# A change to a kernel

A Trainium2 kernel in raw Bass. Each change is traced through the code before it is run; then its result is given, and at the end why.

## The inputs

From the reference program:

~~~python
kernel_name = 'mk_adaln_ffn_d1_seqx_r4_e15d12'
~~~

The reference program's inputs, by name, type and shape:

~~~text
x: float32 [64, 64, 1024]
cond_128: float32 [64, 128]
L0_cond_W0: float32 [128, 128]
L0_cond_b0: float32 [128]
L0_cond_W1: float32 [128, 128]
L0_cond_b1: float32 [128]
L0_cond_W2: float32 [128, 8]
L0_cond_b2: float32 [8]
L0_cond_weight: float32 [8, 64, 64, 1]
L0_cond_bias_k: float32 [8, 64]
L0_ffn_W: float32 [1024, 1024]
L0_ffn_b: float32 [1024]
L0_ffn_A: float32 [64, 1024]
L0_ffn_B: float32 [1024, 64]
L0_ffn_gate_w: float32 [4, 1024]
L0_ffn_gate_b: float32 [4]
~~~

## The kernel

This version passes the check below. Parts that the changes do not touch are left out, as marked.

~~~python
from contextlib import ExitStack
import concourse.bass as bass
from concourse import mybir
F32 = mybir.dt.float32
F32R = mybir.dt.float32r
ALU = mybir.AluOpType
ACT = mybir.ActivationFunctionType
AX_X = mybir.AxisListType.X
P = 128
BANK = 512
RANKS = (8, 16, 32, 64)
A11, A12, A22, S1, S2, S3, S4, A21 = range(8)
XL_PLACE = {S2: 0, S3: 1, S4: 2, S1: 3, A11: 4, A12: 5, A22: 6}
B11, B21, B22, T1, T3, T2, T4, B12 = range(8)
R11, R12, R22, R21 = range(4)
RAW_OF = {B11: R11, B12: R12, B22: R22, B21: R21}
T_OF = {R11: T1, R12: T3, R22: T2, R21: T4}
Z11, Z22, Z12, Z21 = range(1, 5)
PIECES = 8
P1, P6, P2, P5, P7, P3, P4 = range(1, 8)
MADE = {Z12: 1, Z22: 2, Z11: 3, Z21: 4}
SU2, SV, S22, S12, S21 = range(1, 6)
# ... lines 23 to 26 left out
def adaln_ffn(nc, x, xt, layer0, layer12, b2, kernels, kernel_rows, bias_k, w0, w1, b, bt, gate_b, out):
    NB, C, H = x.shape
# ... lines 29 to 33 left out
    T = NB * C // P
    PAIRS = T // 2
    KH = H // P // 2
    RE = R + E
    HALF = (O + RE) // 2
    W = (w0.shape[4], w1.shape[4])
    HB = KH * P
    ROW_BH, ROW_BL, ROW_GH, ROW_GL, ROWS = 64, 65, 66, 68, 69
    SUM_TILE, SUM_ROWS = 3, 32
    FIRST = 2
    EARLY = 2
    HALVES, GROUPS = 2, 4
    K_ROWS = HALVES * GROUPS * K
    KHALF = C * C // HALVES
    KCH = KHALF // BANK
    KC = K * C * C // P
    assert P == 2 * C and HID == P and NB == C and PAIRS == 16 and KH == 4 and KCH == 4 and K_ROWS == C
    assert sum(W) == HALF and W[0] % 2 == W[1] % 2 == 0 and HALF + W[1] + W[0] - RE == O
# ... lines 52 to 57 stand in the diff
            return ctx.enter_context(nc.sbuf_tensor(name, shape, dt))
        def sem(name):
            return ctx.enter_context(nc.semaphore(name))
# ... lines 61 to 67 left out
        at_sums = at_wl[1] + 7 * block_bytes[1]
        sum_bytes = (W[1] * 4 + 31) // 32 * 32
        arena_bytes = at_sums + 3 * sum_bytes
        arena = sb("arena", [P, arena_bytes // 4])
        def place(name, shape, dt, offset):
            return nc.alloc_sbuf_tensor_at(name, shape, dt, offset=base + offset)
# ... lines 74 to 83 left out
        bt_raw = place("bt_raw", [P, O], F32, at_xh + S2 * x_bytes + block_bytes[1])
        k_rows = place("k_rows", [P, KHALF], F32R, at_wh[1] + T1 * block_bytes[1])
# ... lines 86 to 92 stand in the diff
        assert 2 * x_bytes <= block_bytes[0] and block_bytes[1] + O * 4 <= 6 * x_bytes
        assert KHALF * 4 <= 2 * block_bytes[1] and KC <= W[1]
        xin = sb("xin", [P, 4, H])
# ... lines 96 to 103 stand in the diff
        b_raw, b_h, b_l = (csx[b_rows, n * P:(n + 1) * P] for n in range(3))
# ... lines 105 to 111 left out
        bias = sb("bias", [P, 2, RE])
# ... lines 113 to 120 stand in the diff
        u = sb("u", [P, 2, RE])
# ... lines 122 to 124 left out
        ut_hl = sb("ut_hl", [P, 2 * P], F32R)
        ut_h1 = sb("ut_h1", [P, 2 * P], F32R)
# ... lines 127 to 138 left out
        attt = sb("attt", [K, 2, T])
# ... lines 140 to 146 left out
        g_aggw = nc.dram_tensor("g_aggw", [NB, C, C], F32, kind="Internal").ap()
        p_p = ctx.enter_context(nc.psum_tensor("p_p", [P, 4, BANK], F32))
        p_o = ctx.enter_context(nc.psum_tensor("p_o", [P, 4, BANK], F32))
        pa, pb, pc, pd = (p_p[:, n, :] for n in range(4))
# ... lines 151 to 154 left out
        ps_attt = ps_cond[0:K, 0:NB]
        ps_aggb = ps_cond[:, NB:NB + T]
        ps_attp = ps_cond[:, P:P + EARLY * K]
# ... lines 158 to 165 stand in the diff
                {Z11: slice(0, W[1]), Z21: slice(0, W[1]), Z12: slice(HALF, HALF + W[1]), Z22: slice(HALF, HALF + W[1])}]
        SUM_BLOCKS = ((1, (B11, B21)), (0, (B11, B21)), (1, (B12, B22)), (0, (B12, B22)))
        SUM_COLS = (COLS[1][Z11], COLS[0][Z11], COLS[1][Z12], COLS[0][Z12])
        U0 = W[0] - RE
        s_ident = sem("s_ident")
        s_clear = sem("s_clear")
# ... lines 172 to 182 left out
        s_raw_first_in = sem("s_raw_first_in")
# ... lines 184 to 189 stand in the diff
        s_sm = sem("s_sm")
# ... lines 191 to 194 left out
        s_attt = sem("s_attt")
# ... lines 196 to 200 left out
        s_k_rows = sem("s_k_rows")
        s_aggw_mm = sem("s_aggw_mm")
        s_aggw_ev = sem("s_aggw_ev")
        s_aggw_stored = sem("s_aggw_stored")
        s_aggw_in = sem("s_aggw_in")
        s_prod = sem("s_prod")
        s_aggw = sem("s_aggw")
        s_w0h = sem("s_w0h")
        s_wh = sem("s_wh")
        s_wl = sem("s_wl")
        s_tsum = [sem(f"s_tsum{r}") for r in range(2)]
# ... lines 212 to 219 left out
        s_cs_lo = sem("s_cs_lo")
        s_cs_u = sem("s_cs_u")
        s_colsum = sem("s_colsum")
        s_b_hi = sem("s_b_hi")
        s_b_lo = sem("s_b_lo")
        s_b_stored = sem("s_b_stored")
# ... lines 226 to 233 stand in the diff
        s_ah = sem("s_ah")
# ... lines 235 to 237 left out
        s_sl = sem("s_sl")
# ... lines 239 to 246 stand in the diff
        s_chain = sem("s_chain")
# ... lines 248 to 250 left out
        s_lora = sem("s_lora")
        s_y = sem("s_y")
        CHAIN = 3
        block = ctx.enter_context(nc.Block())
        def count(i, j, per, plus):
            return i * (2 * per) + (j * per + plus)
        def is_pair(i, j, n):
            return isinstance(i, int) and 2 * i + j == n
        def termwise(p, r):
            return p == 0 or (r == 0 and p <= TERMWISE)
        def early(i, j, r):
            return isinstance(i, int) and termwise(2 * i + j, r)
        def rounds_before(i, j, r, short, long):
            if isinstance(i, int):
                return sum(short if termwise(p, q) else long
                           for p in range(2 * i + j + 1) for q in range(2) if p < 2 * i + j or q < r)
            off = sum(short if termwise(p, q) else long for p in range(4) for q in range(2)) - 8 * long
            return count(i, j, 2 * long, off + r * long)
        def product(i, j, r, n):
            return rounds_before(i, j, r, 4, 7) + n
        def total(i, j, r, n):
# ... lines 272 to 281 stand in the diff
            return 2 if n == A22 and not early(i, j, 0) else 1
# ... lines 283 to 300 left out
        def _(sp):
# ... lines 302 to 340 left out
            def sum_rows(n):
                cols, src = SUM_COLS[n], slice(n * SUM_ROWS, n * SUM_ROWS + 1)
                wide, done = slice(0, cols.stop - cols.start), s_rows[SUM_BLOCKS[n][0]]
                for row in (ROW_GH, ROW_GL):
# ... lines 345 to 352 stand in the diff
                    row = (h * GROUPS + g) * K
# ... lines 354 to 372 left out
            for n in range(KCH):
                sp.wait_ge(s_aggw_ev, n + 1)
                for h in range(HALVES):
                    at = h * KHALF + n * BANK
# ... lines 377 to 379 left out
            mixing_weights(0, 1)
# ... lines 381 to 387 stand in the diff
                    sp.wait_ge(s_al, a_count(i, j, A22))
# ... lines 389 to 394 left out
                if not last:
                    mixing_weights(i, j + 1)
# ... lines 397 to 402 stand in the diff
            for r in range(2):
# ... lines 404 to 413 stand in the diff
# ... lines 414 to 420 left out
# ... lines 421 to 432 stand in the diff
                nc.gpsimd.tensor_tensor(bias[:, :, :], colsum[:, :].unsqueeze(1).broadcast_to([P, 2, RE]),
                                        aggb[:, i * 2 + j, :].unsqueeze(2).broadcast_to([P, 2, RE]),
                                        ALU.mult).then_inc(s_bias_u, 1)
                pool.wait_ge(s_bias_u, count(i, j, 1, 1))
# ... lines 437 to 450 left out
        def _(act):
# ... lines 452 to 466 left out
            def column_sums():
                act.wait_ge(s_cs_mm, 1)
                u_row = slice(SUM_TILE * SUM_ROWS, SUM_TILE * SUM_ROWS + 1)
                nc.scalar.activation(cs_u, ps_sums[u_row, U0:W[0]], ACT.Copy).then_inc(s_cs_u, 1)
                nc.scalar.activation(cs_h.bitcast(F32R), ps_sums, ACT.Copy).then_inc(s_cs_hi, 1)
# ... lines 472 to 474 left out
            def a_hi(i, j, n):
# ... lines 476 to 486 left out
                nc.scalar.activation(dst, raw[:, t, h * HB:(h + 1) * HB], ACT.Copy).then_inc(s_ah, a_step(i, j, n))
            def s_hi(i, j, n):
                act.wait_ge(s_ssum, s_count(i, j, {S1: 1, S2: 2, S3: 3, S4: 4}[n]))
# ... lines 490 to 515 stand in the diff
                    act.wait_ge(s_sum, total(i, j, r, 0))
                nc.scalar.activation(su[:, 0:W[r]], pa[:, 0:W[r]], ACT.Copy).then_inc(s_snap, 1)
            def u_transposed(i, j):
                act.wait_ge(s_ut, count(i, j, 1, 1))
                if not is_pair(i, j, 0):
                    act.wait_ge(s_lora, count(i, j, PIECES, 0))
                src = (pa if is_pair(i, j, 0) else pb)[:, 0:2 * P]
# ... lines 523 to 543 left out
            nc.scalar.activation(xh[:, A22, :], raw[:, 1, HB:H], ACT.Copy).then_inc(s_x1h, 1)
            w_hi(4)
# ... lines 546 to 565 stand in the diff
# ... lines 566 to 568 left out
# ... lines 569 to 576 stand in the diff
            mixing_evict(1)
# ... lines 578 to 613 stand in the diff
                    s_hi(i, j, S4)
# ... lines 615 to 621 stand in the diff
                if not last:
# ... lines 623 to 638 stand in the diff
# ... lines 639 to 646 left out
            def t_sum(r, n, first, second):
                for h in range(2):
                    ks = slice(2 * h, 2 * h + 2)
                    nc.vector.tensor_tensor(w_raw[r][:, n, ks, :], w_raw[r][:, first, ks, :], w_raw[r][:, second, ks, :],
                                            ALU.subtract).then_inc(s_tsum[r], 1)
            def t_lo(r, n):
                dve.wait_ge(s_tsum[r], {R11: 6, R12: 4, R22: 8, R21: 8}[n])
                for h in range(2):
                    ks = slice(2 * h, 2 * h + 2)
                    dve.wait_ge(s_th[r], 2 * T_LOWS[r].index(n) + h + 1)
                    nc.vector.tensor_tensor(wl[r][:, T_OF[n], ks, :], w_raw[r][:, n, ks, :],
                                            wh[r][:, T_OF[n], ks, :].bitcast(F32), ALU.subtract).then_inc(s_tl[r], 1)
            def column_sums():
                dve.wait_ge(s_cs_hi, 1)
                nc.vector.tensor_tensor(cs_l.bitcast(F32R), ps_sums, cs_h, ALU.subtract).then_inc(s_cs_lo, 1)
            def a_lo(i, j, n):
                t, h = (0 if n in (A11, A12) else 1), (0 if n in (A11, A21) else 1)
                dve.wait_ge(s_ah, a_count(i, j, n) - 4)
                hi, lo = (a21h[:, :], a21l[:, :]) if n == A21 else (xh[:, n, :], xl[:, XL_PLACE[n], :])
                nc.vector.tensor_tensor(lo, raw[:, t, h * HB:(h + 1) * HB], hi.bitcast(F32),
                                        ALU.subtract).then_inc(s_al, a_step(i, j, n))
# ... lines 668 to 680 left out
            def s_lo(i, j, n):
                dve.wait_ge(s_ssum, s_count(i, j, {S1: 2, S2: 4, S3: 3, S4: 4}[n]))
                dve.wait_ge(s_sh, s_count(i, j, S_ORDER.index(n) + 1))
                nc.vector.tensor_tensor(xl[:, XL_PLACE[n], :], s_raw[:, XL_PLACE[n], :], xh[:, n, :].bitcast(F32),
                                        ALU.subtract).then_inc(s_sl, 1)
            def mixing_weights(t):
                if t >= 1:
                    dve.wait_ge(s_aggw, t)
# ... lines 689 to 718 stand in the diff
                cols = COLS[r][n]
                dve.wait_ge(s_lora, piece(i, j, r, n))
                dve.wait_ge(s_x_in[slot], i * 16 + 16 * (j // 2 + 1))
                nc.vector.tensor_tensor(xin[:, slot, cols], p_o[:, OBANK[n], 0:cols.stop - cols.start],
                                        xin[:, slot, cols], ALU.add).then_inc(s_y, 1)
# ... lines 724 to 730 stand in the diff
                    dve.wait_ge(s_ut, count(i, j, 1, 0))
                nc.vector.tensor_copy(usplit[:, :, 0, :].bitcast(F32R), u[:, :, 0:R])
                for e in range(E):
                    last = nc.vector.reduce_max(pmax[:, :, e:e + 1], u[:, :, R:R + e + 1], AX_X)
# ... lines 735 to 803 left out
            for h in range(HALVES):
# ... lines 805 to 814 stand in the diff
# ... lines 815 to 817 left out
            nc.vector.tensor_tensor(aggbt_l[:, :], ps_aggbt, aggbt_h[:, :].bitcast(F32), ALU.subtract).then_inc(s_aggbt, 1)
            dve.wait_ge(s_attp, 1)
            dve.wait_ge(s_kern_in, 16 * 2)
# ... lines 821 to 833 stand in the diff
            nc.vector.tensor_tensor(b_l.bitcast(F32R), b_raw, b_h, ALU.subtract).then_inc(s_b_lo, 1)
            w_lo(12)
            column_sums()
# ... lines 837 to 849 stand in the diff
            a_lo(0, 1, A11)
            for n in (Z11, Z22, Z12, Z21):
                residual(0, 0, 0, n)
            a_lo(0, 1, A12)
# ... lines 854 to 861 stand in the diff
                one = is_pair(i, j, 1)
# ... lines 863 to 967 stand in the diff
        def _(pe):
            def term(o, n, r, w, kk, start, stop, passes=range(3)):
                cols = slice(kk * P, (kk + 1) * P)
                a_hi, a_lo = (a21h[:, cols], a21l[:, cols]) if n == A21 else (xh[:, n, cols], xl[:, XL_PLACE[n], cols])
                hi, lo = w_hi_place(r, w)[:, kk, :], w_lo_place(r, w)[:, kk, :]
                for p in passes:
                    a, m = ((a_hi, hi), (a_lo, hi), (a_hi, lo))[p]
# ... lines 975 to 995 stand in the diff
                for t in range(2):
# ... lines 997 to 1012 stand in the diff
                                     ones_r[:, :].unsqueeze(1).broadcast_to([P, BANK // P, P]), start=True, stop=True)
            pe.wait_ge(s_clear, 1)
# ... lines 1015 to 1101 left out
            first_unit(0, 0, 0, 2)
# ... lines 1103 to 1162 stand in the diff
                def low_difference(n):
                    if first:
# ... lines 1165 to 1185 stand in the diff
                low_difference(R11)
                end(unit(pc, S1, r, T1, True, True))
                if r == 1:
                    pe.wait_ge(s_sum, total(i, j, r, SU2))
                    transpose_u(i, j)
# ... lines 1191 to 1215 stand in the diff
# ... lines 1216 to 1218 left out
# ... lines 1219 to 1236 stand in the diff
# ... lines 1237 to 1239 left out
    shape = inputs["x"].shape
    tiles, chunks = shape[0] * shape[1] // P, shape[2] // P
# ... lines 1242 to 1244 left out
# ... lines 1245 to 1252 stand in the diff
# ... lines 1253 to 1272 left out
~~~

## The check

Each version is built for the chip and then run in the instruction-level simulator with its race detector on. The run must end, and the outputs must be finite and agree with the reference within bounds. A version can fail by a data race, a semaphore race, a deadlock, NaN or inf, wrong values, a read of memory that it has not written, or a refusal by the build. The simulator fills memory that was never written with NaN and refuses most reads of bytes that still belong to an earlier tile.

## Change 1, to the kernel above

~~~diff
--- before.py
+++ after.py
@@ -52,6 +52,7 @@
     assert len(RANKS) == E and RANKS[-1] == R == C and 2 * T <= P
     x_t = x.rearrange("(t b) c h -> t (b c) h", b=2)
     out_t = out.rearrange("(t b) c h -> t (b c) h", b=2)
+    out_b = out.rearrange("(t b) c h -> t b c h", b=2)
     w_in = (w0, w1)
     with ExitStack() as ctx:
         def sb(name, shape, dt=F32):
@@ -86,7 +87,6 @@
         aggw_all = place("aggw_all", [P, KHALF], F32, at_wh[1] + T1 * block_bytes[1])
         su = place("su", [P, W[1]], F32, at_sums)
         sv = place("sv", [P, W[1]], F32, at_sums + sum_bytes)
-        sx = place("sx", [P, W[1]], F32, at_sums + 2 * sum_bytes)
         kern_s = place("kern_s", [P, KC], F32, at_sums)
         kern_h = place("kern_h", [P, KC], F32R, at_sums + KC * 4)
         kern_l = place("kern_l", [P, KC], F32R, at_sums + 2 * KC * 4)
@@ -96,8 +96,7 @@
         raw = sb("raw", [P, 2, H])
         bt_h = sb("bt_h", [P, O], F32R)
         bt_l = sb("bt_l", [P, O], F32R)
-        zh = sb("zh", [P, 2, W[1]], F32R)
-        zl = sb("zl", [P, 2, W[1]], F32R)
+        z = sb("z", [P, 4, W[1]])
         ident = sb("ident", [P, P])
         csx = sb("csx", [P, O])
         b_rows = slice(96, 96 + O // P)
@@ -113,8 +112,7 @@
         kern = sb("kern", [P, C, K])
         attp = sb("attp", [P, EARLY, K])
         prod = sb("prod", [P, C, K])
-        aggw = sb("aggw", [P, 2, C])
-        bd = sb("bd", [P, 2, 2, P], F32R)
+        aggw = sb("aggw", [P, 2, 2, C])
         att_hl = sb("att_hl", [NB, K_ROWS])
         att_rows = sb("att_rows", [P, HALVES * NB], F32R)
         gbias = sb("gbias", [P, RE])
@@ -158,8 +156,8 @@
         ps_rows = ps_cond[0:K_ROWS, 2 * P:2 * P + NB]
         ps_aggbt = ps_cond[0:T, 3 * P:4 * P]
         ps_aggw = [(pb, pa)[n % 2] for n in range(KCH)]
-        ps_sums = p_o[:, 3, 0:W[1]]
-        ps_sum_u = pc[:, 0:RE]
+        ps_sums = pc[:, 0:W[1]]
+        ps_sum_u = pd[:, 0:RE]
         TILE = {Z11: 0, Z22: 1, Z12: 0, Z21: 1}
         OBANK = {Z11: 0, Z12: 1, Z22: 2, Z21: 3}
         COLS = [{Z11: slice(W[1], HALF), Z21: slice(W[1], HALF), Z12: slice(HALF + W[1], O), Z22: slice(HALF + W[1], O)},
@@ -184,6 +182,7 @@
         s_raw_rest_in = sem("s_raw_rest_in")
         s_raw_a21_in = sem("s_raw_a21_in")
         s_stored = [sem(f"s_stored{i}") for i in range(4)]
+        s_stored_half = [sem(f"s_stored_half{i}") for i in range(2)]
         s_cond_mm = sem("s_cond_mm")
         s_rows_mm = sem("s_rows_mm")
         s_gelu = sem("s_gelu")
@@ -226,8 +225,6 @@
         s_brow_in = sem("s_brow_in")
         s_bt_hi = sem("s_bt_hi")
         s_bt_lo = sem("s_bt_lo")
-        s_bdh = sem("s_bdh")
-        s_bdl = sem("s_bdl")
         s_x_first = sem("s_x_first")
         s_x0h = sem("s_x0h")
         s_x1h = sem("s_x1h")
@@ -239,8 +236,7 @@
         s_z = sem("s_z")
         s_snap = sem("s_snap")
         s_sum = sem("s_sum")
-        s_zh = sem("s_zh")
-        s_zl = sem("s_zl")
+        s_zev = sem("s_zev")
         s_mix = sem("s_mix")
         s_bias_u = sem("s_bias_u")
         s_ubias = sem("s_ubias")
@@ -272,10 +268,10 @@
             return rounds_before(i, j, r, 0, 5) + n
         def piece(i, j, r, n):
             return count(i, j, PIECES, 4 * r + n)
-        def made(i, j, r, n):
-            return piece(i, j, r, MADE[n] if is_pair(i, j, 0) and r == 0 else n)
-        def z_place(i, j, r, n):
-            return (made(0, 0, 0, n) if is_pair(i, j, 0) and r == 0 else n) % 2 ^ 1
+        def evicted(i, j, r, n):
+            return rounds_before(i, j, r, 4, 1) + (MADE[n] if is_pair(i, j, 0) and r == 0 else n)
+        def events(i, j, r):
+            return count(i, j, 2, r + 1)
         def a_count(i, j, n):
             return count(i, j, 4, {A11: 1, A12: 2, A21: 3, A22: 4}[n])
         def a_step(i, j, n):
@@ -345,8 +341,9 @@
                     sp.dma_start(bt_l[row:row + 1, cols].bitcast(F32), cs_h[src, wide]).then_inc(done, 16)
                 sp.dma_start(bt_l[ROW_GH + 1:ROW_GH + 2, cols].bitcast(F32), cs_l[src, wide]).then_inc(done, 16)
             def mixing_weights(i, j):
-                sp.wait_ge(s_bdl, count(i, j, 2, 0))
-                sp.dma_start(aggw[:, :, :], g_aggw_pair[i * 2 + j]).then_inc(s_aggw_in, 16)
+                if not is_pair(i, j, 1):
+                    sp.wait_ge(s_mix, events(i, j - 2, 1))
+                sp.dma_start(aggw[:, j % 2, :, :], g_aggw_pair[i * 2 + j]).then_inc(s_aggw_in, 16)
             sp.wait_ge(s_k_stored, 16 * 2)
             for h in range(HALVES):
                 for g, n in enumerate((0, 1, 0, 0)):
@@ -381,7 +378,12 @@
             def store(i, j, t):
                 slot = 2 * (j % 2) + t
                 sp.wait_ge(s_y, piece(i, j, 1, (Z12, Z21)[t]))
-                sp.dma_start(out_t[i * 4 + (2 * j + t)], xin[:, slot, :]).then_inc(s_stored[slot], 16)
+                if t == 0:
+                    sp.dma_start(out_t[i * 4 + 2 * j], xin[:, slot, :]).then_inc(s_stored[slot], 16)
+                else:
+                    tile = i * 4 + (2 * j + 1)
+                    sp.dma_start(out_b[tile][1], xin[0:C, slot, :]).then_inc(s_stored[slot], 16)
+                    sp.dma_start(out_b[tile][0], xin[C:P, slot, :]).then_inc(s_stored_half[slot // 2], 16)
             def step(i, j):
                 last = is_pair(i, j, PAIRS - 1)
                 if not last:
@@ -397,6 +399,8 @@
                     for t in range(2):
                         slot = 2 * ((j + 1) % 2) + t
                         sp.wait_ge(s_stored[slot], i * 16 + 16 * ((j - 1) // 2 + 1))
+                        if t == 1:
+                            sp.wait_ge(s_stored_half[slot // 2], i * 16 + 16 * ((j - 1) // 2 + 1))
                         sp.dma_start(xin[:, slot, :], x_t[i * 4 + (2 * (j + 1) + t)]).then_inc(s_x_in[slot], 16)
             run(sp, step)
             end = (PAIRS // 2 - 1, 1)
@@ -404,10 +408,17 @@
                 for n in (Z11, Z22, Z12, Z21):
                     slot, cols = 2 + TILE[n], COLS[r][n]
                     sp.wait_ge(s_y, piece(*end, r, n))
-                    sp.dma_start(out_t[T - 2 + TILE[n]][:, cols], xin[:, slot, cols]).then_inc(s_stored[slot], 16)
+                    if TILE[n] == 0:
+                        sp.dma_start(out_t[T - 2][:, cols], xin[:, slot, cols]).then_inc(s_stored[slot], 16)
+                    else:
+                        sp.dma_start(out_b[T - 1][1][:, cols], xin[0:C, slot, cols]).then_inc(s_stored[slot], 16)
+                        if (r, n) != (1, Z21):
+                            sp.dma_start(out_b[T - 1][0][:, cols], xin[C:P, slot, cols]).then_inc(s_stored_half[1], 16)
             for slot in range(2):
                 sp.wait_ge(s_stored[slot], 16 * PAIRS // 2)
                 sp.wait_ge(s_stored[2 + slot], 16 * (PAIRS // 2 + 3))
+            sp.wait_ge(s_stored_half[0], 16 * PAIRS // 2)
+            sp.wait_ge(s_stored_half[1], 16 * (PAIRS // 2 + 3))
         @block.gpsimd
         def _(pool):
             nc.gpsimd.memset(ones_r[:, :].bitcast(F32), 1.0).then_inc(s_clear, 1)
@@ -421,12 +432,11 @@
             nc.gpsimd.memset(gbias[:, :], 0.0).then_inc(s_clear, 1)
             nc.gpsimd.memset(att_hl[:, :], 0.0).then_inc(s_clear, 1)
             nc.gpsimd.memset(att_rows[:, :].bitcast(F32), 0.0).then_inc(s_clear, 1)
-            nc.gpsimd.memset(bd[:, :, :, :].bitcast(F32), 0.0).then_inc(s_clear, 1)
+            pool.wait_ge(s_clear, 4)
+            nc.gpsimd.memset(ut_h1[ROW_BH:ROW_GH, :].bitcast(F32), 1.0).then_inc(s_clear, 1)
             pool.wait_ge(s_clear, 5)
-            nc.gpsimd.memset(ut_h1[ROW_BH:ROW_GH, :].bitcast(F32), 1.0).then_inc(s_clear, 1)
+            nc.gpsimd.memset(k_rows[K_ROWS:P, :].bitcast(F32), 0.0).then_inc(s_clear, 1)
             pool.wait_ge(s_clear, 6)
-            nc.gpsimd.memset(k_rows[K_ROWS:P, :].bitcast(F32), 0.0).then_inc(s_clear, 1)
-            pool.wait_ge(s_clear, 7)
             def u_bias(i, j):
                 if not is_pair(i, j, 0):
                     pool.wait_ge(s_ubias, count(i, j, 1, 0))
@@ -490,26 +500,12 @@
                 if not is_pair(i, j, 1):
                     act.wait_ge(s_z, product(i, j - 1, 1, {S1: P5, S2: P6, S3: P7, S4: P3}[n]))
                 nc.scalar.activation(xh[:, n, :], s_raw[:, XL_PLACE[n], :], ACT.Copy).then_inc(s_sh, 1)
-            def bd_hi(i, j, t):
-                if is_pair(i, j, 0):
-                    act.wait_ge(s_aggw, t + 1)
-                else:
-                    act.wait_ge(s_aggw_in, count(i, j, 16, 0))
-                if not is_pair(i, j, 0):
-                    act.wait_ge(s_mix, piece(i, j - 1, 1, (Z12, Z21)[t]))
-                nc.scalar.activation(bd[0:C, t, 0, 0:C], aggw[0:C, t, :], ACT.Copy)
-                nc.scalar.activation(bd[C:P, t, 0, C:P], aggw[C:P, t, :], ACT.Copy).then_inc(s_bdh, 1)
-            def z_hi(i, j, r, n):
-                if early(i, j, r) or n == Z11:
-                    act.wait_ge(s_z, product(i, j, r, made(0, 0, 0, n) if is_pair(i, j, 0) and r == 0
-                                             else n if early(i, j, r) else P2))
-                    src = {Z11: pa, Z22: pb, Z12: pc, Z21: pd}[n][:, 0:W[r]]
-                else:
-                    act.wait_ge(s_sum, total(i, j, r, {Z22: S22, Z12: S12, Z21: S21}[n]))
-                    src = {Z22: sv, Z12: sx, Z21: sv}[n][:, 0:W[r]]
-                if not (is_pair(i, j, 0) and r == 0 and MADE[n] <= 2):
-                    act.wait_ge(s_mix, made(i, j, r, n) - 2)
-                nc.scalar.activation(zh[:, z_place(i, j, r, n), 0:W[r]], src, ACT.Copy).then_inc(s_zh, 1)
+            def z_evict(i, j, r, n):
+                act.wait_ge(s_z, product(i, j, r, MADE[n] if is_pair(i, j, 0) and r == 0 else n if early(i, j, r) else P2))
+                if not (is_pair(i, j, 0) and r == 0):
+                    act.wait_ge(s_mix, events(i, j, r - 1))
+                src = {Z11: pa, Z22: pb, Z12: pc, Z21: pd}[n][:, 0:W[r]]
+                nc.scalar.activation(z[:, n - 1, 0:W[r]], src, ACT.Copy).then_inc(s_zev, 1)
             def snapshot(i, j, r):
                 act.wait_ge(s_z, product(i, j, r, P1))
                 if not is_pair(i, j, 1):
@@ -546,20 +542,17 @@
             w_hi(5)
             act.wait_ge(s_kern_s_in, 16)
             nc.scalar.activation(kern_h[:, :], kern_s[:, :], ACT.Copy).then_inc(s_kern_hl, 1)
-            z_hi(0, 0, 0, Z12)
+            z_evict(0, 0, 0, Z12)
             w_hi(6)
             w_hi(7)
-            z_hi(0, 0, 0, Z22)
+            z_evict(0, 0, 0, Z22)
             w_hi(8)
             w_hi(9)
-            act.wait_ge(s_clear, 5)
-            bd_hi(0, 0, 0)
             w_hi(10)
-            bd_hi(0, 0, 1)
             w_hi(11)
-            z_hi(0, 0, 0, Z11)
-            z_hi(0, 0, 0, Z21)
+            z_evict(0, 0, 0, Z11)
             w_hi(12)
+            z_evict(0, 0, 0, Z21)
             w_hi(13)
             act.wait_ge(s_brow_in, 16)
             nc.scalar.activation(b_h.bitcast(F32R), b_raw, ACT.Copy).then_inc(s_b_hi, 1)
@@ -569,8 +562,8 @@
             nc.scalar.activation(bt_h[:, :], bt_raw[:, :], ACT.Copy).then_inc(s_bt_hi, 1)
             column_sums()
             column_sums_of_u()
-            z_hi(0, 0, 1, Z11)
-            z_hi(0, 0, 1, Z22)
+            z_evict(0, 0, 1, Z11)
+            z_evict(0, 0, 1, Z22)
             u_transposed(0, 0)
             a_hi(0, 1, A11)
             mixing_evict(0)
@@ -578,36 +571,36 @@
             mixing_evict(2)
             mixing_evict(3)
             a_hi(0, 1, A12)
-            z_hi(0, 0, 1, Z12)
+            z_evict(0, 0, 1, Z12)
             def step(i, j):
                 last = is_pair(i, j, PAIRS - 1)
                 one = is_pair(i, j, 1)
                 two = is_pair(i, j, TERMWISE)
+                if one:
+                    z_evict(i, j - 1, 1, Z21)
                 if early(i, j, 0):
                     a_hi(i, j, A21)
                 a_hi(i, j, A22)
-                z_hi(i, j - 1, 1, Z21)
-                if not early(i, j, 0):
-                    snapshot(i, j, 0)
                 if one:
                     t_hi(1, R22)
-                bd_hi(i, j, 0)
-                if not one:
+                else:
+                    if not two:
+                        snapshot(i, j, 0)
                     s_hi(i, j, S1)
                     s_hi(i, j, S3)
-                bd_hi(i, j, 1)
-                if not one:
                     s_hi(i, j, S4)
-                z_hi(i, j, 0, Z11)
+                z_evict(i, j, 0, Z11)
                 if one:
                     act.wait_ge(s_aggw_stored, 16 * HALVES * KCH)
                     t_hi(1, R11)
                     s_hi(i, j, S2)
-                z_hi(i, j, 0, Z22)
+                if early(i, j, 0):
+                    z_evict(i, j, 0, Z22)
                 if one:
                     s_hi(i, j, S1)
                     t_hi(1, R12)
-                z_hi(i, j, 0, Z12)
+                if early(i, j, 0):
+                    z_evict(i, j, 0, Z12)
                 if one:
                     s_hi(i, j, S3)
                     t_hi(1, R21)
@@ -615,7 +608,8 @@
                 if two:
                     t_hi(0, R22)
                     t_hi(0, R12)
-                z_hi(i, j, 0, Z21)
+                if early(i, j, 0):
+                    z_evict(i, j, 0, Z21)
                 if two:
                     t_hi(0, R21)
                 snapshot(i, j, 1)
@@ -623,16 +617,15 @@
                     a_hi(i, j + 1, A11)
                 if two:
                     t_hi(0, R11)
-                z_hi(i, j, 1, Z11)
+                z_evict(i, j, 1, Z11)
                 if not last:
                     a_hi(i, j + 1, A12)
                 u_transposed(i, j)
-                z_hi(i, j, 1, Z22)
                 if not last:
                     s_hi(i, j + 1, S2)
-                z_hi(i, j, 1, Z12)
             run(act, step)
-            z_hi(PAIRS // 2 - 1, 1, 1, Z21)
+            act.wait_ge(s_y, piece(PAIRS // 2 - 1, 1, 1, Z21))
+            act.dma_start(out_b[T - 1][0][:, COLS[1][Z21]], xin[C:P, 3, COLS[1][Z21]]).then_inc(s_stored_half[1], 16)
         @block.vector
         def _(dve):
             def w_lo(m):
@@ -689,30 +682,17 @@
                 nc.vector.tensor_tensor(prod[:, :, :], kern[:, :, :],
                                         attp[:, t, :].unsqueeze(1).broadcast_to([P, C, K]), ALU.mult).then_inc(s_prod, 1)
                 dve.wait_ge(s_prod, t + 1)
-                nc.vector.reduce_sum(aggw[:, t, :], prod[:, :, :], AX_X).then_inc(s_aggw, 1)
-            def bd_lo(i, j, t):
-                dve.wait_ge(s_bdh, count(i, j, 2, t + 1))
-                for h in (slice(0, C), slice(C, P)):
-                    last = nc.vector.tensor_tensor(bd[h, t, 1, h], aggw[h, t, :], bd[h, t, 0, h].bitcast(F32),
-                                                   ALU.subtract)
-                last.then_inc(s_bdl, 1)
-            def z_lo(i, j, r, n):
-                dve.wait_ge(s_zh, made(i, j, r, n))
-                if early(i, j, r) or n == Z11:
-                    src = {Z11: pa, Z22: pb, Z12: pc, Z21: pd}[n]
-                else:
-                    src = {Z22: sv, Z12: sx, Z21: sv}[n]
-                at = z_place(i, j, r, n)
-                nc.vector.tensor_tensor(zl[:, at, 0:W[r]], src[:, 0:W[r]], zh[:, at, 0:W[r]].bitcast(F32),
-                                        ALU.subtract).then_inc(s_zl, 1)
+                nc.vector.reduce_sum(aggw[:, 0, t, :], prod[:, :, :], AX_X).then_inc(s_aggw, 1)
             def add(i, j, r, n):
                 dve.wait_ge(s_z, product(i, j, r, {SU2: P6, SV: P5, S22: P7, S12: P3, S21: P4}[n]))
                 if n == SU2:
                     dve.wait_ge(s_snap, rounds_before(i, j, r, 0, 1) + 1)
                 else:
                     dve.wait_ge(s_sum, total(i, j, r, n - 1))
-                to, of, bank = {SU2: (su, su, pb), SV: (sv, su, pc), S22: (sv, sv, pd),
-                                S12: (sx, su, pc), S21: (sv, su, pd)}[n]
+                if n in (S22, S12, S21):
+                    dve.wait_ge(s_mix, events(i, j, r - 1))
+                to, of, bank = {SU2: (su, su, pb), SV: (sv, su, pc), S22: (z[:, Z22 - 1, :], sv, pd),
+                                S12: (z[:, Z12 - 1, :], su, pc), S21: (z[:, Z21 - 1, :], su, pd)}[n]
                 nc.vector.tensor_tensor(to[:, 0:W[r]], bank[:, 0:W[r]], of[:, 0:W[r]], ALU.add).then_inc(s_sum, 1)
             def residual(i, j, r, n):
                 slot = 2 * (j % 2) + TILE[n]
@@ -724,7 +704,7 @@
             def route(i, j):
                 done = count(i, j, CHAIN, 0)
                 dve.wait_ge(s_ubias, count(i, j, 1, 1))
-                dve.wait_ge(s_mix, max(made(0, 0, 0, n) for n in (Z22, Z12)) if is_pair(i, j, 0) else piece(i, j, 0, Z12))
+                dve.wait_ge(s_mix, events(i, j, 0))
                 nc.vector.tensor_tensor(u[:, :, :], p_o[:, 1:3, U0:W[0]], ubias[:, :, :], ALU.add).then_inc(s_chain, 1)
                 dve.wait_ge(s_chain, done + 1)
                 if not is_pair(i, j, 0):
@@ -805,10 +785,13 @@
                 rows = slice(h * GROUPS * K, (h + 1) * GROUPS * K)
                 last = nc.vector.tensor_copy(att_rows[rows, h * NB:(h + 1) * NB], ps_rows[rows, :])
             last.then_inc(s_att_rows, 1)
-            nc.vector.tensor_copy(attt[:, :, :], ps_attt.rearrange("k (t d) -> k d t", d=2)).then_inc(s_attt, 1)
+            att_to = attt[:, :, :].rearrange("k d (p t) -> k d t p", t=2)
+            att_of = ps_attt.rearrange("k (p t d) -> k d t p", t=2, d=2)
+            nc.vector.tensor_copy(att_to[:, :, 0, :], att_of[:, :, 0, :])
+            nc.vector.tensor_copy(att_to[:, 0, 1, :], att_of[:, 1, 1, :])
+            nc.vector.tensor_copy(att_to[:, 1, 1, :], att_of[:, 0, 1, :]).then_inc(s_attt, 1)
             dve.wait_ge(s_kern_hl, 1)
             nc.vector.tensor_tensor(kern_l[:, :], kern_s[:, :], kern_h[:, :].bitcast(F32), ALU.subtract).then_inc(s_kern_hl, 1)
-            z_lo(0, 0, 0, Z12)
             w_lo(6)
             dve.wait_ge(s_cond_mm, 4)
             nc.vector.tensor_copy(attp[:, :, :].rearrange("p t k -> p (t k)"), ps_attp).then_inc(s_attp, 1)
@@ -821,13 +804,8 @@
             w_lo(7)
             mixing_weights(0)
             mixing_weights(1)
-            bd_lo(0, 0, 0)
-            z_lo(0, 0, 0, Z22)
-            bd_lo(0, 0, 1)
             w_lo(8)
-            z_lo(0, 0, 0, Z11)
             w_lo(9)
-            z_lo(0, 0, 0, Z21)
             w_lo(10)
             w_lo(11)
             dve.wait_ge(s_b_hi, 1)
@@ -837,13 +815,11 @@
             for m in range(13, 16):
                 w_lo(m)
             route(0, 0)
-            z_lo(0, 0, 1, Z11)
             dve.wait_ge(s_bt_hi, 1)
             nc.vector.tensor_tensor(bt_l[0:R, :], bt_raw[0:R, :], bt_h[0:R, :].bitcast(F32),
                                     ALU.subtract).then_inc(s_bt_lo, 1)
             dve.wait_ge(s_wl, 16)
             t_sum(1, R11, R12, R11)
-            z_lo(0, 0, 1, Z22)
             t_sum(1, R12, R22, R12)
             dve.wait_ge(s_tsum[1], 4)
             t_sum(1, R22, R22, R11)
@@ -854,8 +830,6 @@
             dve.wait_ge(s_tsum[1], 6)
             t_sum(1, R21, R21, R22)
             x_sum(0, 1, S1)
-            residual(0, 0, 1, Z11)
-            z_lo(0, 0, 1, Z12)
             x_sum(0, 1, S2)
             def step(i, j):
                 last = is_pair(i, j, PAIRS - 1)
@@ -863,105 +837,72 @@
                 two = is_pair(i, j, TERMWISE)
                 if not one:
                     add(i, j - 1, 1, S21)
-                residual(i, j - 1, 1, Z22)
                 if early(i, j, 0):
                     a_lo(i, j, A21)
-                z_lo(i, j - 1, 1, Z21)
                 a_lo(i, j, A22)
                 if one:
                     x_sum(i, j, S3)
                     x_sum(i, j, S4)
-                    residual(i, j - 1, 1, Z12)
                     t_lo(1, R22)
-                    residual(i, j - 1, 1, Z21)
-                bd_lo(i, j, 0)
-                if not one:
-                    residual(i, j - 1, 1, Z12)
-                if not early(i, j, 0):
-                    add(i, j, 0, SU2)
-                if not one and not two:
+                else:
                     s_lo(i, j, S1)
-                if two:
-                    t_sum(0, R11, R12, R11)
-                bd_lo(i, j, 1)
-                if two:
-                    z_lo(i, j, 0, Z11)
-                if not one:
-                    residual(i, j - 1, 1, Z21)
-                if two:
-                    t_sum(0, R12, R22, R12)
-                elif not one:
-                    s_lo(i, j, S3)
-                if not two:
-                    z_lo(i, j, 0, Z11)
+                for n in (Z11, Z22, Z12, Z21):
+                    residual(i, j - 1, 1, n)
                 if one:
                     t_lo(1, R11)
                     s_lo(i, j, S2)
-                elif two:
-                    dve.wait_ge(s_tsum[0], 4)
-                    t_sum(0, R22, R22, R11)
-                else:
-                    s_lo(i, j, S4)
-                if not early(i, j, 0):
-                    add(i, j, 0, SV)
-                    add(i, j, 0, S22)
-                z_lo(i, j, 0, Z22)
-                if two:
-                    dve.wait_ge(s_tsum[0], 6)
-                    t_sum(0, R21, R21, R22)
-                if one:
                     s_lo(i, j, S1)
                     t_lo(1, R12)
-                if not early(i, j, 0):
-                    add(i, j, 0, S12)
-                z_lo(i, j, 0, Z12)
-                if two:
-                    s_lo(i, j, S1)
-                    t_lo(0, R22)
-                    t_lo(0, R12)
-                    s_lo(i, j, S3)
-                if one:
                     s_lo(i, j, S3)
                     t_lo(1, R21)
                     s_lo(i, j, S4)
-                if not early(i, j, 0):
-                    add(i, j, 0, S21)
-                z_lo(i, j, 0, Z21)
+                elif two:
+                    t_sum(0, R11, R12, R11)
+                    t_sum(0, R12, R22, R12)
+                    dve.wait_ge(s_tsum[0], 4)
+                    t_sum(0, R22, R22, R11)
+                    s_lo(i, j, S3)
+                    dve.wait_ge(s_tsum[0], 6)
+                    t_sum(0, R21, R21, R22)
+                    s_lo(i, j, S4)
+                    t_lo(0, R22)
+                    t_lo(0, R12)
+                else:
+                    add(i, j, 0, SU2)
+                    s_lo(i, j, S3)
+                    s_lo(i, j, S4)
+                    for n in (SV, S22, S12, S21):
+                        add(i, j, 0, n)
+                if not last:
+                    a_lo(i, j + 1, A11)
                 route(i, j)
                 add(i, j, 1, SU2)
                 if two:
                     t_lo(0, R21)
-                    s_lo(i, j, S4)
                     t_lo(0, R11)
-                if not last:
-                    a_lo(i, j + 1, A11)
-                z_lo(i, j, 1, Z11)
                 if not last:
                     a_lo(i, j + 1, A12)
                 add(i, j, 1, SV)
                 if not last:
                     x_sum(i, j + 1, S1)
+                    x_sum(i, j + 1, S2)
                 add(i, j, 1, S22)
                 residual(i, j, 0, Z11)
-                z_lo(i, j, 1, Z22)
+                residual(i, j, 0, Z22)
                 if not last:
-                    x_sum(i, j + 1, S2)
                     x_sum(i, j + 1, S3)
-                residual(i, j, 0, Z22)
-                add(i, j, 1, S12)
                 residual(i, j, 0, Z12)
                 residual(i, j, 0, Z21)
-                z_lo(i, j, 1, Z12)
+                add(i, j, 1, S12)
                 if not last:
                     x_sum(i, j + 1, S4)
-                residual(i, j, 1, Z11)
-                if not last:
                     s_lo(i, j + 1, S2)
+                else:
+                    residual(i, j, 1, Z11)
+                    residual(i, j, 1, Z22)
             run(dve, step)
             end = (PAIRS // 2 - 1, 1)
             add(*end, 1, S21)
-            residual(*end, 1, Z22)
-            z_lo(*end, 1, Z21)
             residual(*end, 1, Z12)
             residual(*end, 1, Z21)
         @block.tensor
@@ -975,21 +916,39 @@
                     last = nc.tensor.matmul(o[:, 0:W[r]], a, m, start=start and p == 0, stop=stop and p == 2,
                                             skip_group_check=True)
                 return last
-            def unit(o, n, r, w, opens, closes):
-                for kk in range(KH):
-                    done = term(o, n, r, w, kk, opens and kk == 0, closes and kk == KH - 1)
-                return done
-            def mix(i, j, r, n):
-                t, at = TILE[n], z_place(i, j, r, n)
-                pe.wait_ge(s_zl, made(i, j, r, n))
-                if r == 0 and n in ((Z12, Z22) if is_pair(i, j, 0) else (Z11, Z22)):
-                    pe.wait_ge(s_bdl, count(i, j, 2, t + 1))
+            def unit(o, n, r, w, opens, closes, waits=None):
+                for kk in range(KH - 1):
+                    term(o, n, r, w, kk, opens and kk == 0, False)
+                if waits is None:
+                    return term(o, n, r, w, KH - 1, False, closes)
+                term(o, n, r, w, KH - 1, False, False, (0, 1))
+                waits()
+                return term(o, n, r, w, KH - 1, False, closes, (2,))
+            def mix(i, j, r, pieces, start=True):
+                for d in range(2):
+                    batch = slice(d * C, (d + 1) * C)
+                    for n in pieces:
+                        t = TILE[n]
+                        rows = slice((d ^ t) * C, ((d ^ t) + 1) * C)
+                        last = nc.tensor.matmul(p_o[rows, OBANK[n], 0:W[r]], aggw[batch, j % 2, t, :], z[batch, n - 1, 0:W[r]],
+                                                start=start, stop=True, skip_group_check=True)
+                        if not start and d == 1:
+                            last.then_inc(s_lora, 1)
+                return last
+            def mix_waits(i, j, r):
+                pe.wait_ge(s_zev, evicted(i, j, r, Z21 if early(i, j, r) else Z11))
+                if not early(i, j, r):
+                    pe.wait_ge(s_sum, total(i, j, r, S21))
+                if r == 0:
+                    if is_pair(i, j, 0):
+                        pe.wait_ge(s_aggw, 2)
+                    else:
+                        pe.wait_ge(s_aggw_in, count(i, j, 16, 0))
                 if not (is_pair(i, j, 0) and r == 0):
-                    pe.wait_ge(s_y, piece(i, j, r, n - 4))
-                o, zs = p_o[:, OBANK[n], 0:W[r]], slice(0, W[r])
-                nc.tensor.matmul(o, bd[:, t, 0, :], zh[:, at, zs], start=True, stop=False)
-                nc.tensor.matmul(o, bd[:, t, 1, :], zh[:, at, zs], start=False, stop=False)
-                nc.tensor.matmul(o, bd[:, t, 0, :], zl[:, at, zs], start=False, stop=True).then_inc(s_mix, 1)
+                    pe.wait_ge(s_y, count(i, j, PIECES, 4 * r))
+            def mix_round(i, j, r):
+                mix(i, j, r, (Z11, Z22))
+                mix(i, j, r, (Z12, Z21)).then_inc(s_mix, 1)
             def transpose_u(i, j):
                 pe.wait_ge(s_um, count(i, j, 1, 1))
                 o = pa if is_pair(i, j, 0) else pb
@@ -997,16 +956,19 @@
                     last = nc.tensor.transpose(o[:, t * P:(t + 1) * P],
                                                usplit[:, t, :, :].rearrange("p a r -> p (a r)"), ident[:, :])
                 last.then_inc(s_ut, 1)
-            def lora(i, j, r, n):
+            def lora(i, j, r, n, start=False):
                 if r == 0 and n == Z11:
                     pe.wait_ge(s_utc, count(i, j, 1, 1))
                     pe.wait_ge(s_gate_rows, count(i, j, 16, 16))
                 cols = COLS[r][n]
                 mine = slice(TILE[n] * P, (TILE[n] + 1) * P)
                 o = p_o[:, OBANK[n], 0:cols.stop - cols.start]
-                nc.tensor.matmul(o, ut_hl[:, mine], bt_h[:, cols], start=False, stop=False, skip_group_check=True)
-                nc.tensor.matmul(o, ut_h1[0:ROWS, mine], bt_l[0:ROWS, cols], start=False, stop=True,
-                                 skip_group_check=True).then_inc(s_lora, 1)
+                nc.tensor.matmul(o, ut_hl[:, mine], bt_h[:, cols], start=start, stop=False, skip_group_check=True)
+                return nc.tensor.matmul(o, ut_h1[0:ROWS, mine], bt_l[0:ROWS, cols], start=False, stop=not start,
+                                        skip_group_check=True)
+            def loras(i, j, r):
+                for n in (Z11, Z22, Z12, Z21):
+                    lora(i, j, r, n).then_inc(s_lora, 1)
             def keep_busy(n):
                 for _ in range(n):
                     nc.tensor.matmul(pd.rearrange("p (a n) -> p a n", n=P), ones_r[:, :],
@@ -1103,60 +1065,54 @@
             other_unit(0, 3, 0)
             first_unit(0, 0, 1, 3)
             other_unit(0, 3, 1)
+            pe.wait_ge(s_zev, evicted(0, 0, 0, Z12))
+            column_sums()
             pe.wait_ge(s_aggbt, 2)
             pe.wait_ge(s_aggb, 1)
-            mix(0, 0, 0, Z12)
-            mix(0, 0, 0, Z22)
-            column_sums()
-            mix(0, 0, 0, Z11)
+            mix_waits(0, 0, 0)
+            mix_round(0, 0, 0)
+            first_unit(1, 0, 0, 4)
             column_sums_of_u()
-            first_unit(1, 0, 0, 4)
-            pe.wait_ge(s_cs_lo, 1)
-            mix(0, 0, 0, Z21)
             first_unit(1, 0, 1, 5)
             first_unit(1, 1, 0, 6)
             first_unit(1, 1, 1, 7)
-            pe.wait_ge(s_zl, piece(0, 0, 1, Z11))
+            pe.wait_ge(s_zev, evicted(0, 0, 1, Z11))
             transpose_u(0, 0)
-            pe.wait_ge(s_colsum, 1)
+            pe.wait_ge(s_cs_lo, 1)
             other_unit(1, 2, 0)
             other_unit(1, 2, 1)
             pe.wait_ge(s_att_rows, 1)
-            pe.wait_ge(s_clear, 7)
+            pe.wait_ge(s_clear, 6)
             pe.wait_ge(s_k_rows, 16 * HALVES * GROUPS)
-            pe.wait_ge(s_zl, piece(0, 0, 1, Z22))
+            pe.wait_ge(s_zev, evicted(0, 0, 1, Z22))
             mixing_chunk(0)
             pe.wait_ge(s_utc, 1)
             mixing_chunk(1)
             pe.wait_ge(s_bt_lo, 1)
             pe.wait_ge(s_rows[0], 16 * 7)
-            for n in (Z11, Z22, Z12, Z21):
-                lora(0, 0, 0, n)
+            loras(0, 0, 0)
             mixing_chunk(2)
             mixing_chunk(3)
+            pe.wait_ge(s_colsum, 1)
             other_unit(1, 3, 0)
             other_unit(1, 3, 1)
             pe.wait_ge(s_rows[1], 16 * 6)
-            for n in (Z11, Z22):
-                mix(0, 0, 1, n)
-                lora(0, 0, 1, n)
             def termwise_round(i, j):
                 one = is_pair(i, j, 1)
                 if one:
                     pe.wait_ge(s_aggw_ev, KCH)
+                pe.wait_ge(s_zev, evicted(i, j - 1, 1, Z11))
                 for v in range(4):
                     for h in range(2):
                         o, a, w = TERMS[2 * v + h]
                         if v == 1:
                             pe.wait_ge(s_al, a_count(i, j, (A21, A22)[h]))
-                        done = unit(o, a, 0, w, h == 0, h == 1)
-                        if v == 0:
-                            n = (Z12, Z21)[h]
-                            mix(i, j - 1, 1, n)
-                            lora(i, j - 1, 1, n)
+                        ahead = v == 0 and h == 0
+                        done = unit(o, a, 0, w, h == 0, h == 1, (lambda: mix_waits(i, j - 1, 1)) if ahead else None)
+                        if ahead:
+                            mix_round(i, j - 1, 1)
+                            loras(i, j - 1, 1)
                     done.then_inc(s_z, 1)
-                    if v >= 1:
-                        mix(i, j, 0, (None, Z11, Z22, Z12)[v])
             def sevenfold_round(i, j, r):
                 first = is_pair(i, j, 1) if r == 1 else is_pair(i, j, TERMWISE + 1)
                 after_term = r == 1 and early(i, j, 0)
@@ -1165,21 +1121,18 @@
                         pe.wait_ge(s_tl[r], 2 * T_LOWS[r].index(n) + 2)
                 def end(done):
                     done.then_inc(s_z, 1)
-                end(unit(pa, A11, r, B11, True, True))
+                pe.wait_ge(s_zev, evicted(i, j, 0, Z11) if r == 1 else evicted(i, j - 1, 1, Z11))
+                before = (i, j, 0) if r == 1 else (i, j - 1, 1)
+                end(unit(pa, A11, r, B11, True, True, lambda: mix_waits(*before)))
                 if r == 0:
-                    mix(i, j - 1, 1, Z12)
-                    lora(i, j - 1, 1, Z12)
-                elif not after_term:
-                    mix(i, j, 0, Z12)
+                    mix_round(i, j - 1, 1)
+                    loras(i, j - 1, 1)
+                else:
+                    mix_round(i, j, 0)
                 if r == 1 or not is_pair(i, j, 1):
                     pe.wait_ge(s_sl, s_count(i, j, 1))
                 low_difference(R22)
                 end(unit(pb, S2, r, T2, True, True))
-                if r == 0:
-                    mix(i, j - 1, 1, Z21)
-                    lora(i, j - 1, 1, Z21)
-                else:
-                    mix(i, j, 0, Z21)
                 pe.wait_ge(s_snap, rounds_before(i, j, r, 0, 1) + 1)
                 end(unit(pa, A12, r, B21, False, True))
                 pe.wait_ge(s_sl, s_count(i, j, 2))
@@ -1191,25 +1144,22 @@
                 pe.wait_ge(s_sl, s_count(i, j, 3))
                 low_difference(R12)
                 end(unit(pd, S3, r, T3, True, True))
-                if r == 0:
-                    mix(i, j, 0, Z11)
-                else:
-                    for n in (Z11, Z22, Z12, Z21):
-                        lora(i, j, 0, n)
+                if r == 1:
+                    loras(i, j, 0)
                 pe.wait_ge(s_sl, s_count(i, j, 4))
                 pe.wait_ge(s_sum, total(i, j, r, SV))
                 end(unit(pc, S4, r, B22, False, True))
-                if r == 1:
-                    mix(i, j, 1, Z11)
-                    lora(i, j, 1, Z11)
-                pe.wait_ge(s_sum, total(i, j, r, S22))
                 if r == 0:
                     pe.wait_ge(s_al, a_count(i, j, A22))
+                pe.wait_ge(s_sum, total(i, j, r, S22))
                 low_difference(R21)
+                if r == 1 and is_pair(i, j, PAIRS - 1):
+                    pe.wait_ge(s_zev, evicted(i, j, r, Z11))
+                    pe.wait_ge(s_y, count(i, j, PIECES, 4 * r))
+                    mix(i, j, r, (Z11, Z22))
+                    lora(i, j, r, Z11).then_inc(s_lora, 1)
+                    lora(i, j, r, Z22).then_inc(s_lora, 1)
                 end(unit(pd, A22, r, T4, False, True))
-                mix(i, j, r, Z22)
-                if r == 1:
-                    lora(i, j, 1, Z22)
             def step(i, j):
                 pe.wait_ge(s_al, a_count(i, j, A12))
                 if early(i, j, 0):
@@ -1219,18 +1169,10 @@
                 sevenfold_round(i, j, 1)
             run(pe, step)
             last = (PAIRS // 2 - 1, 1)
-            mix(*last, 1, Z12)
-            lora(*last, 1, Z12)
-            cols, mine = COLS[1][Z21], slice(P, 2 * P)
-            o, zs = p_o[:, OBANK[Z21], 0:W[1]], slice(0, W[1])
-            pe.wait_ge(s_zh, piece(*last, 1, Z21))
-            pe.wait_ge(s_y, piece(*last, 1, Z21 - 4))
-            nc.tensor.matmul(o, bd[:, 1, 0, :], zh[:, 1, zs], start=True, stop=False)
-            nc.tensor.matmul(o, bd[:, 1, 1, :], zh[:, 1, zs], start=False, stop=False)
-            nc.tensor.matmul(o, ut_hl[:, mine], bt_h[:, cols], start=False, stop=False)
-            nc.tensor.matmul(o, ut_h1[0:ROWS, mine], bt_l[0:ROWS, cols], start=False, stop=False)
-            pe.wait_ge(s_zl, piece(*last, 1, Z21))
-            nc.tensor.matmul(o, bd[:, 1, 0, :], zl[:, 1, zs], start=False, stop=True).then_inc(s_lora, 1)
+            lora(*last, 1, Z12, start=True)
+            lora(*last, 1, Z21, start=True)
+            pe.wait_ge(s_sum, total(*last, 1, S21))
+            mix(*last, 1, (Z12, Z21), start=False)
 def kernel(**inputs):
     import numpy as np
     import concourse.bacc as bacc
@@ -1245,8 +1187,10 @@
     def blocks(cols, halves):
         parts = [wag[k:k + kh, :, c + cols.start:c + cols.stop] for c in halves for k in (0, kh)]
         return np.stack([np.reshape(w, (2, kh // 2, P, -1)).transpose(0, 2, 1, 3) for w in parts])
+    turned = np.array(np.reshape(inputs["x"], (tiles, 2, P // 2, shape[2])))
+    turned[1::2] = turned[1::2, ::-1]
     laid_out = {
-        "x": inputs["x"],
+        "x": np.reshape(turned, shape),
         "xt": np.transpose(np.reshape(inputs["x"], (tiles, P, chunks, P)), (0, 3, 2, 1)).reshape(tiles, P, shape[2]),
         "layer0": np.concatenate([inputs["cond_128"].T, layer["W0"], layer["b0"][:, None]], axis=1),
         "layer12": np.concatenate([layer["W1"], layer["W2"], layer["b1"][:, None]], axis=1),
~~~

### Trace

1. The diff in order.
- `out_b`: per-batch view of out. `sx`, `zh`, `zl` and `bd` go; `z` is [P,4,W1] F32; `aggw` is [P,2,2,C], a two-slot ring.
- `ps_sums` moves from p_o bank 3 to pc, `ps_sum_u` from pc to pd.
- `s_bdh/s_bdl/s_zh/s_zl` go; `s_zev` and `s_stored_half` come. `evicted` and `events` replace `made` and `z_place`.
- SP: the `mixing_weights` wait, split stores, end counts. Pool: one memset fewer, `s_clear` 7 becomes 6.
- ACT: `z_evict` replaces `z_hi`/`bd_hi`; one final DMA. DVE: `z_lo`/`bd_lo` go, adds write `z`, `attt` is turned, residuals move.
- PE: 64x64 fp32 mixes, one `s_mix` per round, delayed waits inside a unit, a new tail.
- Host: odd tiles of x have their halves swapped.

2. Mix geometry. `rows = slice((d ^ t) * C, ...)` and `aggw[batch, j % 2, t, :]`: t=0 maps input half d to output half d, t=1 to the other half. The issue order for (Z11,Z22) is bank 0 rows 0-63, bank 2 rows 64-127, bank 0 rows 64-127, bank 2 rows 0-63. Could two row tiles meet in one bank and quadrant? Each bank gets its two row tiles on different quadrants, and the Trainium skill's measured collision is per bank x quadrant. AWS's sentence is stricter (per bank), but the measured collision condition is not met. Starts are at 0 or 64 and operands are F32 pairs in SBUF. `start=True` clears only the quadrants written, so the two halves do not clear each other, and the later full-height lora finds bits set. Closed.

3. Turned odd tiles. Output rows of tile 1 hold batch 1 first. `turned[1::2, ::-1]` gives xin that order, and `out_b[tile][1] <- xin[0:C]` with `[0] <- xin[C:P]` undoes it. `att_to[:, 0, 1, :]` takes `att_of[:, 1, 1, :]` and the reverse, so a bias built from attt is turned. `u`, its transpose and the lora columns follow p_o's rows. xt stays unturned, as do z and its contraction partitions. The builder of `ps_attp` is left out, so whether it reads attt is not judged.

4. s_zev counts. Pair 0 r=0: ACT evicts Z12, Z22, Z11, Z21 = MADE 1, 2, 3, 4. r=1: Z11, Z22, Z12, then Z21 at the start of step pair 1, giving 8. Pair 1 r=0 gives four more, r=1 one. `rounds_before(..., 4, 1)` agrees. Are the z slots safe? `events(i,j,r-1)` = 4i+2j+r, the number of earlier rounds. At pair 3 (i=1, j=1) r=0 it is 6: six rounds mixed before z is overwritten. The adds S22, S12 and S21 wait the same value. Closed.

5. Product banks. P1 writes pa after `s_zev evicted(...Z11)`. pb, pc and pd of the new round follow `mix_waits`, which includes `total(..., S21)`, the last add. pb as the transpose bank is released through `s_utc` in lora before P6. Preamble: column_sums writes pc after `evicted(0,0,0,Z12)` (Z12 is read from pc). column_sums_of_u writes pd after `mix_waits(0,0,0)` waited for four evictions. `other_unit(1,2,..)` follows `s_cs_lo`, and `other_unit(1,3,..)` follows `s_colsum`. Closed.

6. Deadlock in a middle step p? DVE: add S21(p-1), a_lo A22, s_lo S1, then residuals (p-1,1), which need loras issued right after P1 of (p,0). That unit needs Z11 evicted, S21 and the r=0 residuals of p-1, all earlier on DVE. Then SU2 waits P6, which needs s_sl for S2, done in step p-1. `a_lo(i,j+1,A11)` before route needs ACT's a_hi, after snapshot(i,j,1), which needs P1 of r=1; PE gets there after S21 of r=0, before that a_lo on DVE. Pair 1: PE's `ahead` branch comes before its waits for A21/A22. No cycle in the printed lines.

7. Tail. The mix of Z11/Z22 waits `s_y` for all four r=0 residuals, so the later `lora(start=True)` into banks 1 and 3 finds them free. `mix(start=False)` adds to both halves and increments s_lora at d=1, once for Z12 and once for Z21. Store counts: slot 3 has 7 stores plus 4 pieces = 11 = 8+3; `s_stored_half[1]` has 7+3 from SP and 1 from ACT = 11. Closed.

8. aggw ring. Pair 0 uses slot 0 from DVE, pair 1 slot 1. Pair 2 (called with i=0, j=2) waits `events(0,0,1)` = 0+0+2 = 2, so both rounds of pair 0 have read slot 0. Memory reuse is ordered.

9. The semaphore of that ring. Every load does `.then_inc(s_aggw_in, 16)` on one semaphore; PE waits `count(i, j, 16, 0)`, that is 16 for pair 1, 32 for pair 2. Does anything make load q-1 finish before load q is issued? The removed wait was `s_bdl, count(i, j, 2, 0)`: for q=2 it asked for 4, meaning pair 1's bd had been built, which came after ACT's wait for `s_aggw_in` 16. So loads never overlapped. Now load 2 waits only for s_mix 2, the mix of pair 0 r=1, whose weights came from DVE, not from load 1. Load 1 may still be in flight.

10. Could another SP wait supply it? Before the load in step p the printed wait is `s_al, a_count(i,j,A22)`. On DVE that a_lo precedes route(p) and everything depending on mix(p,0), the first consumer of load p. Load p+1's own wait is for mix(p-1,1), which depends on load p-1 at most. Steady case p=5: load 6 needs s_mix 10 (pairs 0 to 4 mixed), while PE's wait for 80 (load 5) comes in mix_waits(pair 5, r=0). Nothing printed orders load 5 before load 6. Lines 389 to 394 are left out, but raw for p+1 must arrive before `a_lo(i,j+1,A11)`, which now precedes route(p), so a wait on mix(p,0) ahead of the raw loads would block.

11. Consequence. The Trainium skill's DMA page says that completion is not FIFO per issuing engine, and that two DMAs in flight sharing one semaphore let the later one's increments fill the earlier count. PE's wait for 16 can be met by increments of load 1 and load 2 together, with slot 1 not fully landed. The two-slot buffer kept a single semaphore, whereas xin has one per slot (`s_x_in[slot]`).

12. Weighing. Geometry, turning, z slots, banks and tail close as printed. The fault met first is at pair 1: the `s_aggw_in` wait with two loads unordered. The forecast is a semaphore race; a pass would require the simulator to treat one queue's loads as ordered, or a hidden wait.

Verdict before the run: it fails with a semaphore race (chance of passing: 33 in 100).

### Result

The version failed with a semaphore race.

~~~text
SemaphoreRace: PE (I-2556) waits for semaphore $159 s_aggw_in >= 16, which can be met by SP (I-161) (incremented it to 16) and also by SP (I-174) (incremented it to 32): on hardware the wait may pass after either.
~~~

## Trying a fix

Steps 9 to 11 found this fault: PE (I-2556) waits for `s_aggw_in` >= 16, while SP (I-161) raises it to 16 and SP (I-174) to 32. A repair needs one semaphore per `aggw` slot, counted by that slot's own loads; serialising the loads would surrender the ring.

~~~diff
--- before.py
+++ after.py
@@ -202,5 +202,5 @@
         s_aggw_ev = sem("s_aggw_ev")
         s_aggw_stored = sem("s_aggw_stored")
-        s_aggw_in = sem("s_aggw_in")
+        s_aggw_in = [sem(f"s_aggw_in{k}") for k in range(2)]
         s_prod = sem("s_prod")
         s_aggw = sem("s_aggw")
@@ -344,5 +344,5 @@
                 if not is_pair(i, j, 1):
                     sp.wait_ge(s_mix, events(i, j - 2, 1))
-                sp.dma_start(aggw[:, j % 2, :, :], g_aggw_pair[i * 2 + j]).then_inc(s_aggw_in, 16)
+                sp.dma_start(aggw[:, j % 2, :, :], g_aggw_pair[i * 2 + j]).then_inc(s_aggw_in[j % 2], 16)
             sp.wait_ge(s_k_stored, 16 * 2)
             for h in range(HALVES):
@@ -944,5 +944,5 @@
                         pe.wait_ge(s_aggw, 2)
                     else:
-                        pe.wait_ge(s_aggw_in, count(i, j, 16, 0))
+                        pe.wait_ge(s_aggw_in[j % 2], i * 16 + 16 * j)
                 if not (is_pair(i, j, 0) and r == 0):
                     pe.wait_ge(s_y, count(i, j, PIECES, 4 * r))
~~~

Slot 1 first loads for pair 1 and slot 0 for pair 2, so `i * 16 + 16 * j` gives 16 for both. The next load into a slot waits on `s_mix` for the round that already waited on the previous load, so no later increment can fill a count. One semaphore more is needed. The risks are a left-out use of the old name, and a second fault in the rewritten banks or residual order that this race hid. Chance of passing: 77 in 100.

The patched version passed the check.

The pass confirms that one semaphore per `aggw` slot, with the wait recounted to `i * 16 + 16 * j`, cures the fault; on a chip the patched version was not run. The patch adds no wait, so loads into different slots may still overlap, and the rest of the change stays. The forecast's "round that already waited" is r=1; PE's wait stands in that pair's r=0 round, which comes earlier. The forecast's "needs" and "would surrender the ring" are too strong: an SP wait for the previous load before the next one is issued would also order the increments, and load p + 1 could still be issued before mix(p,0) has read the other slot.

## Why change 1 failed

The rule is in the Trainium skill's DMA page: completion is not FIFO per issuing engine, and two DMAs in flight on one semaphore can pass a wait early. Before the change SP's wait on `s_bdl`, which followed ACT's wait for the previous load, kept the loads apart. A chip could mix with weights not fully landed; not run.

The trace in hindsight. Steps 9 and 11 decided it and hold.

Step 5 is too wide: "`mix_waits`, which includes `total(..., S21)`, the last add". The code has that wait only under `if not early(i, j, r)`; for early rounds the guard is `evicted(i, j, r, Z21)`, so the banks stay safe.

Step 6 lists the eviction of Z11 among what is "all earlier on DVE". ACT does that eviction, in its step p-1 (for pair 0, before its steps), so no cycle follows from it.

Step 10 is right that nothing printed orders load 5 before load 6, but its closing inference about lines 389 to 394 does not hold. PE issues mix(p,0) right after P1 of (p,1), and of DVE's adds it needs only those up to S21 of (p,0), which come before `a_lo(i, j + 1, A11)`. In the printed lines a wait on mix(p,0) ahead of the raw loads would delay them but close no cycle. The message, not that argument, shows that load 1 is not ordered before load 2.

Step 3 left unjudged whether the builder of `ps_attp` reads `attt`; the patched version keeps that code and passed. Step 2's row-tile question on a chip stays open.

To carry over. When a load buffer becomes a ring and the wait that serialised its DMAs is removed, check that each load has been waited for before the next increment of the same semaphore can be issued; otherwise give each slot its own semaphore and recount the waits.
